# A change to a kernel

A Trainium2 kernel in Tile for eight cores. Each change is traced through the code before it is run; then its result is given, and at the end why.

## The inputs

From the reference program:

~~~python
kernel_name = 'mk_vit_tower_d1_tok_img1024_r4_765c38'
~~~

The reference program's inputs, by name, type and shape, before any split over the cores:

~~~text
x: bfloat16 [16, 3, 96, 96]
L0_tok_W: bfloat16 [256, 768]
L0_tok_b: bfloat16 [256]
L0_tok_class_token: bfloat16 [1, 1, 256]
L0_tok_pos_embedding: bfloat16 [1, 37, 256]
L0_attn_Wq: bfloat16 [256, 1024]
L0_attn_bq: bfloat16 [1024]
L0_attn_Wk: bfloat16 [256, 1024]
L0_attn_bk: bfloat16 [1024]
L0_attn_Wv: bfloat16 [256, 1024]
L0_attn_bv: bfloat16 [1024]
L0_attn_Wo: bfloat16 [1024, 256]
L0_attn_bo: bfloat16 [256]
L0_ffn_router_w: bfloat16 [256, 8]
L0_ffn_router_b: bfloat16 [8]
L0_ffn_w1: bfloat16 [8, 256, 1024]
L0_ffn_b1: bfloat16 [8, 1024]
L0_ffn_w2: bfloat16 [8, 1024, 256]
L0_ffn_b2: bfloat16 [8, 256]
~~~

## The kernel

This version passes the check below.

~~~python
import numpy as np
import ml_dtypes
import concourse.bass as bass
from concourse import mybir
BF = mybir.dt.bfloat16
F32 = mybir.dt.float32
AF = mybir.ActivationFunctionType
ALU = mybir.AluOpType
AX = mybir.AxisListType
ET = mybir.EngineType
ALL = ("core_a", "core_b", "hbm")
GROUPS = [list(range(8))]
T = 74
N = 37
CAP = 93
BIG = 512.0
C_SEL, C_TRI, C_IOTA, C_NI = 128, 256, 330, 426
C_END = 512
def input_shard_spec():
    return {
        "x": (ALL, None, None, None),
        "L0_ffn_w1": (ALL, None, None),
        "L0_ffn_b1": (ALL, None),
        "L0_ffn_w2": (ALL, None, None),
        "L0_ffn_b2": (ALL, None),
    }
def _consts():
    c = np.zeros((128, C_END), np.float32)
    c[:, 0:128] = np.eye(128)
    for n in range(T):
        i = n % N
        c[i, C_SEL + n] = 1.0
        c[37 if i == 0 else 38, C_SEL + n] = 1.0
    a = np.arange(T)
    c[:T, C_TRI:C_TRI + T] = (a[:, None] < a[None, :]) - BIG * np.eye(T)
    c[:, C_IOTA:C_IOTA + CAP] = np.arange(CAP)[None, :]
    for j in range(N):
        c[j, C_NI + j] = -1.0
        c[64 + j, C_NI + N + j] = -1.0
    return c.astype(ml_dtypes.bfloat16)
def kernel(tc, ins, outs):
    nc = tc.nc
    ins = {k: v[tuple(slice(None) for _ in v.shape)] for k, v in ins.items()}
    out = outs[0][:, :, :]
    consts = nc.inline_tensor(_consts(), name="cst")
    with (
        tc.sbuf_pool(name="sb", bufs=1) as sb,
        tc.psum_pool(name="pp", bufs=1) as pp,
        nc.allow_low_precision(reason="bf16 operands"),
        tc.manual_schedule(engines={ET.PE, ET.Activation, ET.DVE}),
    ):
        _body(tc, nc, ins, out, consts, sb, pp)
def _body(tc, nc, ins, out, consts, sb, pp):
    starters = {}
    keep = []
    def st(shape, dt, name):
        return sb.tile(shape, dt, name=name)
    def bank(slot, name, shape=(128, 512), dt=F32):
        keep.append(pp.tile(list(shape), dt, name=name, tag=f"bank{slot}", bufs=1))
        return keep[-1]
    def mm(o, lhsT, rhs, key):
        p0 = o.base_partition()
        q = tuple(range(p0 // 32, (p0 + o.shape[0] - 1) // 32 + 1))
        d = starters.setdefault(id(key), {})
        first = [x for x in q if x in d]
        assert len(first) in (0, len(q))
        nc.tensor.matmul(o, lhsT, rhs, start=not first, stop=True, skip_group_check=True)
        for x in q:
            d[x] = True
    xs = st([72, 768], BF, "xs")
    xr = st([72, 6, 128], BF, "xr")
    wn = st([128, 2, 768], BF, "wn")
    ca = st([128, C_TRI], BF, "ca")
    cb = st([128, C_END - C_TRI], BF, "cb")
    pb = st([128, 256], BF, "pb")
    wq = st([128, 2, 1024], BF, "wq")
    wk = st([128, 2, 1024], BF, "wk")
    wv = st([128, 2, 1024], BF, "wv")
    wo = st([128, 8, 256], BF, "wo")
    w1 = st([128, 2, 1024], BF, "w1")
    w2 = st([128, 8, 256], BF, "w2")
    rw = st([128, 2, 8], BF, "rw")
    bk = st([128, 128], BF, "bk")
    bv = st([128, 1024], BF, "bv")
    bq = st([128, 1024], BF, "bq")
    b1 = st([128, 1024], BF, "b1")
    bs = st([128, 520], BF, "bs")
    bo, b2, rb = bs[:, 0:256], bs[:, 256:512], bs[:, 512:520]
    def kxm(nm):
        a = ins[nm] if "attn" in nm else ins[nm][0]
        return a.rearrange("(c p) d -> p c d", p=128)
    nc.scalar.preload_act_table_set("natural_log_exp_and_others")
    nc.vector.memset(pb[:], 0.0)
    nc.sync.dma_start(out=xs[:], in_=ins["x"].rearrange("b c (g p) w -> (b c g) (p w)", p=8))
    nc.scalar.dma_start(out=ca[:], in_=consts[:, 0:C_TRI])
    nc.sync.dma_start(out=wn[:, 0], in_=ins["L0_tok_W"][0:128, :])
    nc.scalar.dma_start(out=wn[:, 1], in_=ins["L0_tok_W"][128:256, :])
    nc.sync.dma_start(out=pb[0:37, :], in_=ins["L0_tok_pos_embedding"][0])
    nc.scalar.dma_start(out=pb[38:39, :], in_=ins["L0_tok_b"].unsqueeze(0))
    nc.gpsimd.dma_start(out=pb[37:38, :], in_=ins["L0_tok_class_token"][0])
    ident = ca[:, 0:128]
    sel = ca[:, C_SEL:C_SEL + T]
    tri = cb[0:T, 0:T]
    iota = cb[:, C_IOTA - C_TRI:C_IOTA - C_TRI + CAP]
    negI = [cb[0:101, C_NI - C_TRI + b * N:C_NI - C_TRI + b * N + N] for b in range(2)]
    ones = st([128, 256], BF, "ones")
    nc.vector.memset(ones[:], 1.0)
    epsc = st([128, 1], F32, "epsc")
    nc.vector.memset(epsc[:], 1e-5)
    pT = st([128, 6, T], BF, "pT")
    nc.vector.memset(pT[:].rearrange("p k (b t) -> p k b t", b=2)[:, :, :, 0:1], 0.0)
    xnT = st([128, 2, 128], BF, "xnT")
    nc.vector.memset(xnT[:, :, N:64], 0.0)
    nc.vector.memset(bv[:], 0.0)
    nc.vector.memset(bk[:], 0.0)
    nc.vector.memset(bq[:], 0.0)
    fours = st([128, 64], BF, "fours")
    nc.vector.memset(fours[:], BIG / 128)
    c256 = st([128, 128], BF, "c256")
    nc.vector.memset(c256[:], 1.0 / 256)
    nc.vector.memset(bs[:], 0.0)
    pid = nc.vector.partition_id()
    nc.sync.dma_start(out=bv[0:1, :], in_=ins["L0_attn_bv"].unsqueeze(0))
    nc.scalar.dma_start(out=bk[0:8, :], in_=ins["L0_attn_bk"].rearrange("(c p) -> c p", p=128))
    nc.sync.dma_start(out=bq[0:1, :], in_=ins["L0_attn_bq"].unsqueeze(0))
    for hf in range(2):
        for w, nm in ((wk, "L0_attn_Wk"), (wq, "L0_attn_Wq")):
            nc.sync.dma_start(out=w[:, :, hf * 512:hf * 512 + 512], in_=kxm(nm)[:, :, hf * 512:hf * 512 + 512])
        nc.sync.dma_start(out=wv[:, :, hf * 512:hf * 512 + 512], in_=kxm("L0_attn_Wv")[:, :, hf * 512:hf * 512 + 512])
        if hf == 0:
            nc.sync.dma_start(out=cb[:], in_=consts[:, C_TRI:C_END])
    nc.sync.dma_start(out=wo[:], in_=kxm("L0_attn_Wo"))
    nc.sync.dma_start(out=w1[:], in_=kxm("L0_ffn_w1"))
    nc.sync.dma_start(out=w2[:], in_=kxm("L0_ffn_w2"))
    nc.gpsimd.dma_start(out=rw[:], in_=ins["L0_ffn_router_w"].rearrange("(c p) d -> p c d", p=128))
    nc.gpsimd.dma_start(out=rb[0:1, :], in_=ins["L0_ffn_router_b"].unsqueeze(0))
    nc.gpsimd.dma_start(out=bo[0:1, :], in_=ins["L0_attn_bo"].unsqueeze(0))
    nc.gpsimd.dma_start(out=b2[0:1, :], in_=ins["L0_ffn_b2"])
    def warm(o, n, cols=256):
        for _ in range(n):
            nc.tensor.matmul(o[:, 0:cols], ones[:, 0:128], ones[:, 0:cols], start=True, stop=True, skip_group_check=True)
    hps = [pp.tile([128, 512], F32, name=f"h{q}", bufs=1) for q in range(2)]
    hx = [hps[q][0:T, 0:128] for q in range(2)]
    cols = [slice(0, 128), slice(128, 256)]
    warm(hps[0], 10)
    xv = xs[:].rearrange("r (p w q) -> r w p q", p=8, w=6)
    xrv = xr[:].rearrange("r w (p q) -> r w p q", p=8)
    nc.vector.tensor_copy(xrv[:, 0:3], xv[:, 0:3])
    nc.vector.tensor_copy(xrv[:, 3:6], xv[:, 3:6])
    wT = st([128, 6, 256], BF, "wT")
    wps = {}
    def wtrans(dh):
        for q in range(2):
            wps[dh, q] = bank(2 + dh * 2 + q, f"wp{dh}{q}", (128, 3, 128), BF)
        for kt in range(6):
            nc.tensor.transpose(wps[dh, kt // 3][:, kt % 3, :], wn[:, dh, kt * 128:kt * 128 + 128], ident)
    def wevac(dh, q, eng):
        eng(wT[:, 3 * q:3 * q + 3, cols[dh]], wps[dh, q][:])
    xT = [bank(q, f"xT{q}", (128, 3, 72), BF) for q in range(2)]
    for gw in range(6):
        nc.tensor.transpose(xT[gw // 3][:, gw % 3, :], xr[:, gw, :], ident[0:72, 0:72])
    for q in range(2):
        for b in range(2):
            for half in range(2):
                o = pT[:].rearrange("p (c hf) t -> p c hf t", hf=2)[:, :, half, b * N + 1:b * N + 37].rearrange("p c (g w) -> p c g w", w=6)[:, :, :, q * 3:q * 3 + 3]
                i = xT[q][:].rearrange("p w (b c g h) -> p b h c g w", b=2, c=3, h=2)[:, b, half]
                (nc.vector.tensor_copy, nc.scalar.copy)[q](o, i)
    wtrans(0)
    wevac(0, 0, nc.scalar.copy)
    wevac(0, 1, nc.vector.tensor_copy)
    wtrans(1)
    wevac(1, 0, nc.scalar.copy)
    wevac(1, 1, nc.vector.tensor_copy)
    nc.vector.memset(b1[:], 0.0)
    nc.gpsimd.dma_start(out=b1[0:1, :], in_=ins["L0_ffn_b1"])
    warm(hps[0], 1, 256)
    for q in range(2):
        mm(hx[q], sel, pb[:, cols[q]], hps[q])
        for kt in range(6):
            mm(hx[q], pT[:, kt, :], wT[:, kt, cols[q]], hps[q])
    def stats(tag, stt=None):
        mv = st([T, 2], F32, "mv" + tag)
        lv = st([T, 1], F32, "lv" + tag)
        rs = st([T, 1], F32, "rs" + tag)
        if stt is None:
            stt = st([T, 2, 6], F32, "stt" + tag)
            for q in range(2):
                nc.vector.bn_stats(stt[:, q], hx[q])
        nc.vector.bn_aggr(mv[:], stt[:])
        nc.scalar.activation(lv[:], mv[:, 1:2], AF.Ln, bias=epsc[0:T, :])
        nc.scalar.activation(rs[:], lv[:], AF.Exp, scale=-0.5)
        return mv, rs
    q_ps = [bank(2, "q0"), bank(4, "q1")]
    v_ps = [bank(3, "v0"), bank(5, "v1")]
    biasT = st([128, 24], F32, "biasT")
    rwf = st([128, 2, 8], F32, "rwf")
    rwc = st([128, 2, 2, 8], BF, "rwc")
    xm = st([T, 256], BF, "xm")
    xn = st([T, 256], BF, "xn")
    mv, rs = stats("a")
    for hf in range(2):
        mm(v_ps[hf][0:101, :], ones[:, 0:101], bv[:, hf * 512:hf * 512 + 512], v_ps[hf])
    btb = bank(0, "btb")
    mm(btb[:, 0:8], bk[:], ident[:, 0:8], btb)
    for q in range(2):
        mm(btb[:, 8:16], c256[:], rw[:, q, :], btb)
    for hf in range(2):
        for c4 in range(4):
            c = hf * 4 + c4
            mm(q_ps[hf][:, c4 * T:c4 * T + T], bq[:, c * 128:c * 128 + 128], ones[:, 0:T], q_ps[hf])
    mm(btb[:, 16:24], ones[:, 0:128], rb, btb)
    nc.scalar.copy(biasT[:], btb[:, 0:24])
    warm(bank(1, "wa"), 3)
    for q in range(2):
        nc.vector.tensor_scalar(xm[:, cols[q]], hx[q], mv[:, 0:1], None, op0=ALU.subtract)
    for q in range(2):
        nc.vector.tensor_scalar(xn[:, cols[q]], xm[:, cols[q]], rs[:], None, op0=ALU.mult)
    xo = xnT[:].rearrange("p q (b t) -> p q b t", b=2)[:, :, :, 0:N]
    for q in range(2):
        tpq = bank(q, f"tp{q}", (128, T), BF)
        nc.tensor.transpose(tpq[:], xn[:, cols[q]], ident[0:T, 0:T])
        i = tpq[:].rearrange("p (b t) -> p b t", b=2)
        if q == 0:
            nc.scalar.copy(xo[:, q], i)
        else:
            nc.vector.tensor_copy(xo[:, q], i)
    qT = st([128, 8, T], BF, "qT")
    kT = st([128, 8, T], BF, "kT")
    v = st([128, 1024], BF, "v")
    aT = st([128, 8, T], BF, "aT")
    MW = (64, 37)
    pt = {}
    k_ps = [None, None]
    def qk(hf, which, lo=0, hi=4):
        w = (wq, wk)[which]
        if which == 1 and lo == 0:
            k_ps[hf] = bank(hf, f"k{hf}")
        ps = (q_ps, k_ps)[which][hf]
        for q in range(2):
            for c4 in range(lo, hi):
                c = hf * 4 + c4
                mm(ps[:, c4 * T:c4 * T + T], w[:, q, c * 128:c * 128 + 128], xo[:, q], ps)
        s = slice(hf * 4 + lo, hf * 4 + hi)
        i = ps[:, lo * T:hi * T].rearrange("p (c t) -> p c t", t=T)
        if which == 0:
            nc.scalar.copy(qT[:, s, :], i)
        else:
            nc.vector.tensor_tensor(kT[:, s, :], i, biasT[:, s].unsqueeze(2).to_broadcast([128, hi - lo, T]), op=ALU.add)
    def vmm(hf, eng):
        ps = v_ps[hf]
        s = slice(hf * 512, hf * 512 + 512)
        for q in range(2):
            mm(ps[0:101, :], xnT[:, q, 0:101], wv[:, q, s], ps)
        eng(v[0:101, s], ps[0:101, :])
    sb_ps = {}
    def scores(hf, lo=0, hi=4):
        if lo == 0:
            for par in range(2):
                sb_ps[hf, par] = bank(((2, 0), (4, 1))[hf][par], f"s{hf}{par}")
        for which in range(2):
            for c4 in range(lo, hi):
                c = hf * 4 + c4
                for b in range(2):
                    for par in range(2):
                        r0 = par * 64
                        l, r = (qT, kT) if which == 0 else (kT, qT)
                        ps = sb_ps[hf, par]
                        mm(ps[b * 64:b * 64 + MW[b], which * 256 + c4 * N:which * 256 + c4 * N + N], l[r0:r0 + 64, c, b * N:b * N + MW[b]], r[r0:r0 + 64, c, b * N:b * N + N], ps)
    ms = {}
    def rowmax(hf):
        for par in range(2):
            m = ms[hf, par] = st([128, 4], BF, f"m{hf}{par}")
            nc.vector.tensor_reduce(m[0:101, :], sb_ps[hf, par][0:101, 0:4 * N].rearrange("p (c j) -> p c j", c=4), axis=AX.X, op=ALU.max)
    def probs(hf, par):
        ps = sb_ps[hf, par]
        for c4 in range(4):
            for b in range(2):
                mm(ps[b * 64:b * 64 + MW[b], 256 + c4 * N:256 + c4 * N + N], ms[hf, par][0:101, c4:c4 + 1].to_broadcast([101, MW[b]]), negI[b], ps)
        p = pt[hf, par] = st([128, 4 * N], BF, f"p{hf}{par}")
        nc.scalar.activation(p[0:101, :], ps[0:101, 256:256 + 4 * N], AF.Exp)
    o_ps = {}
    ld = {}
    rd = {}
    def values(hf, par):
        if par == 0:
            for b in range(2):
                o_ps[hf, b] = bank(((3, 2), (0, 5))[hf][b], f"o{hf}{b}")
        r0 = par * 64
        for b in range(2):
            mm(o_ps[hf, b][r0:r0 + 64, 256:256 + 4 * N], ones[b * 64:b * 64 + N, 0:64], pt[hf, par][b * 64:b * 64 + N, :], o_ps[hf, b])
        for c4 in range(4):
            hd = (hf * 4 + c4) * 2 + par
            for b in range(2):
                mm(o_ps[hf, b][r0:r0 + 64, c4 * N:c4 * N + N], v[b * 64:b * 64 + N, hd * 64:hd * 64 + 64], pt[hf, par][b * 64:b * 64 + N, c4 * N:c4 * N + N], o_ps[hf, b])
    def logden(hf):
        for b in range(2):
            ld[hf, b] = st([128, 4 * N], F32, f"ld{hf}{b}")
            nc.scalar.activation(ld[hf, b][:], o_ps[hf, b][:, 256:256 + 4 * N], AF.Ln)
    def norm(hf):
        for b in range(2):
            rd[hf, b] = st([128, 4 * N], F32, f"rd{hf}{b}")
            nc.scalar.activation(rd[hf, b][:], ld[hf, b][:], AF.Exp, scale=-1.0)
            nc.vector.tensor_tensor(aT[:, hf * 4:hf * 4 + 4, b * N:b * N + N], o_ps[hf, b][:, 0:4 * N].rearrange("p (c i) -> p c i", c=4), rd[hf, b][:].rearrange("p (c i) -> p c i", c=4), op=ALU.mult)
    qk(0, 1)
    qk(0, 0)
    qk(1, 1)
    qk(1, 0)
    vmm(0, nc.scalar.copy)
    scores(0)
    scores(1)
    rowmax(0)
    rowmax(1)
    vmm(1, nc.vector.tensor_copy)
    for hf in range(2):
        for par in range(2):
            probs(hf, par)
    values(0, 0)
    values(0, 1)
    logden(0)
    nc.vector.tensor_tensor(rwf[:], rw[:], biasT[:, 8:16].unsqueeze(1).to_broadcast([128, 2, 8]), op=ALU.subtract)
    nc.vector.tensor_copy(rwc[:, 0], rwf[:])
    nc.vector.tensor_tensor(rwc[:, 1], rwf[:], rwc[:, 0], op=ALU.subtract)
    values(1, 0)
    values(1, 1)
    norm(0)
    logden(1)
    for q in range(2):
        mm(hx[q], ones[:, 0:T], bo[:, cols[q]], hps[q])
    for c in range(4):
        for q in range(2):
            mm(hx[q], aT[:, c, :], wo[:, c, cols[q]], hps[q])
    warm(bank(1, "wc"), 1)
    norm(1)
    for q in range(2):
        for c in range(4, 8):
            mm(hx[q], aT[:, c, :], wo[:, c, cols[q]], hps[q])
    hb = st([T, 256], BF, "hb")
    hbT = st([128, 2, T], BF, "hbT")
    xm2 = st([T, 256], BF, "xm2")
    stt = st([T, 2, 6], F32, "sttb")
    lg = bank(3, "lg")
    b2b = st([CAP, 256], F32, "b2b")
    mm(lg[0:CAP, 256:512], ones[:, 0:CAP], b2, "b2")
    tp2 = [bank(2, "tp2a", (128, T), BF), bank(1, "tp2b", (128, T), BF)]
    for q in range(2):
        nc.vector.bn_stats(stt[:, q], hx[q])
        nc.scalar.copy(hb[:, cols[q]], hx[q])
        nc.tensor.transpose(tp2[q][:], hb[:, cols[q]], ident[0:T, 0:T])
        warm(bank(4, f"wx{q}"), (1, 3)[q])
    mv, rs = stats("b", stt)
    nmu = st([T, 1], F32, "nmu")
    nc.vector.tensor_scalar(nmu[:], mv[:, 0:1], -1.0, None, op0=ALU.mult)
    nc.vector.tensor_copy(hbT[:, 0], tp2[0][:])
    nc.vector.tensor_scalar(xm2[:, cols[0]], hx[0], mv[:, 0:1], None, op0=ALU.subtract)
    nc.vector.tensor_copy(hbT[:, 1], tp2[1][:])
    for q in range(2):
        for k in range(2):
            mm(lg[0:T, 0:8], hbT[:, q, :], rwc[:, k, q, :], lg)
    lgt = st([T, 8], F32, "lgt")
    nc.vector.scalar_tensor_tensor(lgt[:], lg[0:T, 0:8], rs[:], biasT[0:T, 16:24], op0=ALU.mult, op1=ALU.add)
    xb = st([T, 256], BF, "xb")
    nb = st([T, 1], F32, "nb")
    nc.scalar.activation(nb[:], nmu[:], AF.Copy, scale=rs[:])
    nc.scalar.activation(xb[:, cols[1]], hx[1], AF.Identity, bias=nb[:], scale=rs[:])
    nc.scalar.activation(xb[:, cols[0]], xm2[:, cols[0]], AF.Copy, scale=rs[:])
    m8 = st([T, 8], F32, "m8")
    nc.vector.max(m8[:], lgt[:])
    mask = st([T, 8], BF, "mask")
    nc.vector.tensor_scalar(mask[:], lgt[:], m8[:, 1:2], None, op0=ALU.is_ge)
    xall = st([T, 8, 256], BF, "xall")
    mall = st([T, 8, 8], BF, "mall")
    with tc.collective(replica_groups=GROUPS, shared_outs=[mall[:], xall[:]], sems=2) as cc:
        s0, s1 = cc.sems
        cc.remote_dma_broadcast_einops(mall[:], mask[:], remote_sem=s0, repeat="R p f -> S p R f")
        cc.remote_dma_broadcast_einops(xall[:], xb[:], remote_sem=s1, repeat="R p f -> S p R f")
        cc.wait_inc(s0, 16, acquire=[mall[:]])
        cc.wait_inc(s1, 16, acquire=[xall[:]])
    nm = st([T, 1], F32, "nm")
    nc.vector.tensor_scalar(nm[:], m8[:, 0:1], -1.0, None, op0=ALU.mult)
    ge = st([T, 8], F32, "ge")
    gs = st([T, 1], F32, "gs")
    nc.scalar.activation(ge[:], lgt[:], AF.Exp, bias=nm[:], accum_out=gs[:])
    nc.scalar.preload_act_table(AF.Gelu)
    gr = st([T, 1], F32, "gr")
    nc.vector.reciprocal(gr[:], gs[:])
    gw = st([T, 8], F32, "gw")
    nc.vector.tensor_scalar(gw[:], ge[:], gr[:], None, op0=ALU.mult)
    nc.vector.tensor_copy(b2b[0:CAP, :], lg[0:CAP, 256:512])
    key = bank(0, "key")
    fs = [bank(4, "f0"), bank(5, "f1"), bank(2, "f2")]
    def fbias(c):
        f = fs[c // 2]
        mm(f[:, (c % 2) * CAP:(c % 2) * CAP + CAP], b1[:, c * 128:c * 128 + 128], ones[:, 0:CAP], f)
    for c in range(6):
        fbias(c)
    kv = key[0:T, 0:64]
    mm(kv, ones[:, 0:T], fours[:], key)
    warm(bank(1, "we"), 5)
    mf = mall[:].rearrange("p r e -> p (r e)")
    mm(kv, tri, mf, key)
    for s in range(1, 8):
        mm(key[0:T, 8 * s:64], ones[0:T, 0:T], mf[:, 0:64 - 8 * s], key)
    k3 = kv.rearrange("p (r e) -> p r e", e=8)
    ke = st([T, 8], F32, "ke")
    ko = st([T, 8], F32, "ko")
    nc.vector.tensor_copy(ke[:].unsqueeze(2), k3[:, :, bass.ds(pid, 1)])
    S = st([T, 8, CAP], BF, "S")
    for r, n in ((0, 4), (4, 3)):
        nc.vector.tensor_tensor(S[:, r:r + n, :], iota[0:T].unsqueeze(1).to_broadcast([T, n, CAP]), k3[:, r:r + n, bass.ds(pid, 1)].to_broadcast([T, n, CAP]), op=ALU.is_equal)
    nc.gpsimd.tensor_scalar(S[:, 7, :], iota[0:T, :], ke[:, 7:8], None, op0=ALU.is_equal)
    nc.vector.tensor_copy(ko[:].unsqueeze(1), k3[:, bass.ds(pid, 1), :])
    warm(bank(3, "wf"), 3)
    xg = [bank(3, "xg0"), bank(1, "xg1")]
    for r in range(8):
        for dc in range(2):
            mm(xg[dc][:, 0:CAP], xall[:, r, dc * 128:dc * 128 + 128], S[:, r, :], xg[dc])
    fs.append(bank(0, "f3"))
    for c in (6, 7):
        fbias(c)
    xgT = st([128, 2, CAP], BF, "xgT")
    nc.vector.tensor_copy(xgT[:, 0, :], xg[0][:, 0:CAP])
    nc.scalar.copy(xgT[:, 1, :], xg[1][:, 0:CAP])
    eo = [bank(3, "eo0"), bank(1, "eo1")]
    hT = st([128, 8, CAP], BF, "hT")
    for c2 in range(4):
        f = fs[c2]
        for j in range(2):
            c = c2 * 2 + j
            for q in range(2):
                mm(f[:, j * CAP:j * CAP + CAP], w1[:, q, c * 128:c * 128 + 128], xgT[:, q, :], f)
        nc.scalar.activation(hT[:, c2 * 2:c2 * 2 + 2, :].rearrange("p c t -> p (c t)"), f[:, 0:2 * CAP], AF.Gelu)
    So = st([T, 8, CAP], BF, "So")
    for e in range(8):
        nc.vector.tensor_scalar(So[:, e, :], iota[0:T, :], ko[:, e:e + 1], gw[:, e:e + 1], op0=ALU.is_equal, op1=ALU.mult)
    sp = bank(4, "sot", (128, 8, T), BF)
    SoT = st([CAP, 8, T], BF, "SoT")
    for c, q in [(c, q) for c in range(6) for q in range(2)] + [(6, 0), (7, 0), (6, 1), (7, 1)]:
        mm(eo[q][0:CAP, 0:128], hT[:, c, :], w2[:, c, cols[q]], eo[q])
    eb = st([CAP, 2, 128], BF, "eb")
    for q in range(2):
        nc.vector.tensor_tensor(eb[:, q], eo[q][0:CAP, 0:128], b2b[0:CAP, cols[q]], op=ALU.add)
    for e in range(8):
        nc.tensor.transpose(sp[0:CAP, e, :], So[:, e, :], ident[0:T, 0:T])
    nc.vector.tensor_copy(SoT[:], sp[0:CAP])
    oall = [st([CAP, 8, 128], BF, f"oall{q}") for q in range(2)]
    with tc.collective(replica_groups=GROUPS, shared_outs=[oall[0][:], oall[1][:]], sems=2) as cc:
        for q in range(2):
            cc.remote_dma_broadcast_einops(oall[q][:], eb[:, q], remote_sem=cc.sems[q], repeat="R p f -> S p R f")
        for q in range(2):
            cc.wait_inc(cc.sems[q], 16, acquire=[oall[q][:]])
    warm(bank(4, "wg"), 5)
    fo = [st([T, 128], BF, f"fo{q}") for q in range(2)]
    for q in range(2):
        for e in range(8):
            mm(hx[q], SoT[:, e, :], oall[q][:, e, :], hps[q])
        if q == 0:
            nc.vector.tensor_copy(fo[q][:], hx[q])
        else:
            nc.scalar.copy(fo[q][:], hx[q])
    fall = st([T, 8, 256], BF, "fall")
    with tc.collective(replica_groups=GROUPS, shared_outs=[fall[:]], sems=2) as cc:
        for q in range(2):
            cc.remote_dma_broadcast_einops(fall[:, :, q * 128:q * 128 + 128], fo[q][:], remote_sem=cc.sems[q], repeat="R p f -> S p R f")
        for q in range(2):
            cc.wait_inc(cc.sems[q], 16, acquire=[fall[:, :, q * 128:q * 128 + 128]])
    nc.sync.dma_start(out=out.rearrange("b n d -> (b n) d").rearrange("(r p) d -> p r d", p=T), in_=fall[:])
~~~

## The check

Each version is built for the chip and then run in the instruction-level simulator with its race detector on. The run must end, and the outputs must be finite and agree with the reference within bounds. A version can fail by a data race, a semaphore race, a deadlock, NaN or inf, wrong values, a read of memory that it has not written, or a refusal by the build. The simulator fills memory that was never written with NaN and refuses most reads of bytes that still belong to an earlier tile. Tile gives a tile its slot at its first write; tiles of one tag take their slots in the order in which the code first writes them, while other ready work may be reordered; a deadlock over slots is found when the kernel is built. The race detector takes semaphore waits and drains, with what follows from them, as order. Queue order serves between TensorE's matmuls and transposes, except in the row-tile case below; on another engine it does not order a compute instruction's write after an earlier compute instruction's read, whatever the distance. It also counts as data races, when nothing orders them, two engines on one PSUM bank and 32-partition quadrant, reads included; two matmuls from different row tiles of one tiling mode into one bank and quadrant; and two Pool instructions in which different Q7 cores both read or both write the same 16 partitions, the cores being counted from each operand's start partition. A wait on an engine's compute instruction covers its earlier compute instructions. Most reads of SBUF or PSUM bytes last written under another tensor's name are refused, padding included.

## Change 1, to the kernel above

~~~diff
--- before.py
+++ after.py
@@ -102,7 +102,7 @@
     sel = ca[:, C_SEL:C_SEL + T]
     tri = cb[0:T, 0:T]
     iota = cb[:, C_IOTA - C_TRI:C_IOTA - C_TRI + CAP]
-    negI = [cb[0:101, C_NI - C_TRI + b * N:C_NI - C_TRI + b * N + N] for b in range(2)]
+    negI = [cb[b * 64:b * 64 + N, C_NI - C_TRI + b * N:C_NI - C_TRI + b * N + N] for b in range(2)]
     ones = st([128, 256], BF, "ones")
     nc.vector.memset(ones[:], 1.0)
     epsc = st([128, 1], F32, "epsc")
@@ -126,6 +126,7 @@
     for hf in range(2):
         for w, nm in ((wk, "L0_attn_Wk"), (wq, "L0_attn_Wq")):
             nc.sync.dma_start(out=w[:, :, hf * 512:hf * 512 + 512], in_=kxm(nm)[:, :, hf * 512:hf * 512 + 512])
+    for hf in range(2):
         nc.sync.dma_start(out=wv[:, :, hf * 512:hf * 512 + 512], in_=kxm("L0_attn_Wv")[:, :, hf * 512:hf * 512 + 512])
         if hf == 0:
             nc.sync.dma_start(out=cb[:], in_=consts[:, C_TRI:C_END])
@@ -224,8 +225,9 @@
             nc.scalar.copy(xo[:, q], i)
         else:
             nc.vector.tensor_copy(xo[:, q], i)
-    qT = st([128, 8, T], BF, "qT")
-    kT = st([128, 8, T], BF, "kT")
+    HC = 4 * N
+    qT = st([128, 8 * T + 32], BF, "qT")
+    kT = st([128, 8 * T], BF, "kT")
     v = st([128, 1024], BF, "v")
     aT = st([128, 8, T], BF, "aT")
     MW = (64, 37)
@@ -241,96 +243,100 @@
                 c = hf * 4 + c4
                 mm(ps[:, c4 * T:c4 * T + T], w[:, q, c * 128:c * 128 + 128], xo[:, q], ps)
         s = slice(hf * 4 + lo, hf * 4 + hi)
-        i = ps[:, lo * T:hi * T].rearrange("p (c t) -> p c t", t=T)
+        sT = slice((hf * 4 + lo) * T, (hf * 4 + hi) * T)
+        i = ps[:, lo * T:hi * T]
         if which == 0:
-            nc.scalar.copy(qT[:, s, :], i)
+            nc.scalar.copy(qT[:, sT], i)
         else:
-            nc.vector.tensor_tensor(kT[:, s, :], i, biasT[:, s].unsqueeze(2).to_broadcast([128, hi - lo, T]), op=ALU.add)
+            nc.vector.tensor_tensor(kT[:, sT].rearrange("p (c t) -> p c t", t=T), i.rearrange("p (c t) -> p c t", t=T), biasT[:, s].unsqueeze(2).to_broadcast([128, hi - lo, T]), op=ALU.add)
     def vmm(hf, eng):
         ps = v_ps[hf]
         s = slice(hf * 512, hf * 512 + 512)
         for q in range(2):
             mm(ps[0:101, :], xnT[:, q, 0:101], wv[:, q, s], ps)
         eng(v[0:101, s], ps[0:101, :])
-    sb_ps = {}
-    def scores(hf, lo=0, hi=4):
-        if lo == 0:
-            for par in range(2):
-                sb_ps[hf, par] = bank(((2, 0), (4, 1))[hf][par], f"s{hf}{par}")
-        for which in range(2):
-            for c4 in range(lo, hi):
-                c = hf * 4 + c4
-                for b in range(2):
-                    for par in range(2):
-                        r0 = par * 64
-                        l, r = (qT, kT) if which == 0 else (kT, qT)
-                        ps = sb_ps[hf, par]
-                        mm(ps[b * 64:b * 64 + MW[b], which * 256 + c4 * N:which * 256 + c4 * N + N], l[r0:r0 + 64, c, b * N:b * N + MW[b]], r[r0:r0 + 64, c, b * N:b * N + N], ps)
+    S_ps = {}
+    def scores(hf, which):
+        ps = S_ps[hf, which] = bank(((0, 2), (1, 4))[hf][which], f"s{hf}{which}")
+        for c4 in range(4):
+            c = hf * 4 + c4
+            for b in range(2):
+                for par in range(2):
+                    r0 = par * 64
+                    g = b if which else b ^ par
+                    l, r = (kT, qT) if which else (qT, kT)
+                    t0 = c * T + b * N
+                    mm(ps[g * 64:g * 64 + MW[g], par * HC + c4 * N:par * HC + c4 * N + N], l[r0:r0 + 64, t0:t0 + MW[g]], r[r0:r0 + 64, t0:t0 + N], ps)
     ms = {}
     def rowmax(hf):
-        for par in range(2):
-            m = ms[hf, par] = st([128, 4], BF, f"m{hf}{par}")
-            nc.vector.tensor_reduce(m[0:101, :], sb_ps[hf, par][0:101, 0:4 * N].rearrange("p (c j) -> p c j", c=4), axis=AX.X, op=ALU.max)
-    def probs(hf, par):
-        ps = sb_ps[hf, par]
+        m = ms[hf] = st([128, 8], BF, f"m{hf}")
+        nc.vector.tensor_reduce(m[0:101, :], S_ps[hf, 0][0:101, 0:2 * HC].rearrange("p (c j) -> p c j", j=N), axis=AX.X, op=ALU.max)
+    pt = {}
+    def probs(hf):
+        ps = S_ps[hf, 1]
         for c4 in range(4):
             for b in range(2):
-                mm(ps[b * 64:b * 64 + MW[b], 256 + c4 * N:256 + c4 * N + N], ms[hf, par][0:101, c4:c4 + 1].to_broadcast([101, MW[b]]), negI[b], ps)
-        p = pt[hf, par] = st([128, 4 * N], BF, f"p{hf}{par}")
-        nc.scalar.activation(p[0:101, :], ps[0:101, 256:256 + 4 * N], AF.Exp)
+                for par in range(2):
+                    g = b ^ par
+                    mm(ps[b * 64:b * 64 + MW[b], par * HC + c4 * N:par * HC + c4 * N + N], ms[hf][g * 64:g * 64 + N, par * 4 + c4:par * 4 + c4 + 1].to_broadcast([N, MW[b]]), negI[g], ps)
+        p = pt[hf] = st([128, 2 * HC], BF, f"p{hf}")
+        nc.scalar.activation(p[0:101, :], ps[0:101, 0:2 * HC], AF.Exp)
     o_ps = {}
+    d_ps = {}
     ld = {}
     rd = {}
-    def values(hf, par):
-        if par == 0:
+    def denominators(hf):
+        ps = d_ps[hf] = bank(hf, f"d{hf}")
+        for b in range(2):
+            for par in range(2):
+                mm(ps[par * 64:par * 64 + 64, b * HC:b * HC + HC], ones[b * 64:b * 64 + N, 0:64], pt[hf][b * 64:b * 64 + N, par * HC:par * HC + HC], ps)
+        ld[hf] = st([128, 2 * HC], F32, f"ld{hf}")
+        nc.scalar.activation(ld[hf][:], ps[:, 0:2 * HC], AF.Ln)
+    def values(hf):
+        ps = o_ps[hf] = bank((3, 5)[hf], f"o{hf}")
+        for c4 in range(4):
             for b in range(2):
-                o_ps[hf, b] = bank(((3, 2), (0, 5))[hf][b], f"o{hf}{b}")
-        r0 = par * 64
-        for b in range(2):
-            mm(o_ps[hf, b][r0:r0 + 64, 256:256 + 4 * N], ones[b * 64:b * 64 + N, 0:64], pt[hf, par][b * 64:b * 64 + N, :], o_ps[hf, b])
-        for c4 in range(4):
-            hd = (hf * 4 + c4) * 2 + par
-            for b in range(2):
-                mm(o_ps[hf, b][r0:r0 + 64, c4 * N:c4 * N + N], v[b * 64:b * 64 + N, hd * 64:hd * 64 + 64], pt[hf, par][b * 64:b * 64 + N, c4 * N:c4 * N + N], o_ps[hf, b])
-    def logden(hf):
-        for b in range(2):
-            ld[hf, b] = st([128, 4 * N], F32, f"ld{hf}{b}")
-            nc.scalar.activation(ld[hf, b][:], o_ps[hf, b][:, 256:256 + 4 * N], AF.Ln)
-    def norm(hf):
-        for b in range(2):
-            rd[hf, b] = st([128, 4 * N], F32, f"rd{hf}{b}")
-            nc.scalar.activation(rd[hf, b][:], ld[hf, b][:], AF.Exp, scale=-1.0)
-            nc.vector.tensor_tensor(aT[:, hf * 4:hf * 4 + 4, b * N:b * N + N], o_ps[hf, b][:, 0:4 * N].rearrange("p (c i) -> p c i", c=4), rd[hf, b][:].rearrange("p (c i) -> p c i", c=4), op=ALU.mult)
+                for par in range(2):
+                    hd = (hf * 4 + c4) * 2 + par
+                    mm(ps[par * 64:par * 64 + 64, b * HC + c4 * N:b * HC + c4 * N + N], v[b * 64:b * 64 + N, hd * 64:hd * 64 + 64], pt[hf][b * 64:b * 64 + N, par * HC + c4 * N:par * HC + c4 * N + N], ps)
+    def norm(hf, parts):
+        rd[hf] = st([128, 2 * HC], F32, f"rd{hf}")
+        n = 2 // parts
+        for k in range(parts):
+            s = slice(k * n * HC, (k + 1) * n * HC)
+            nc.scalar.activation(rd[hf][:, s], ld[hf][:, s], AF.Exp, scale=-1.0)
+            o = aT[:, hf * 4:hf * 4 + 4, :].rearrange("p c (b i) -> p b c i", b=2)[:, k * n:k * n + n]
+            nc.vector.tensor_tensor(o, o_ps[hf][:, s].rearrange("p (b c i) -> p b c i", b=n, c=4), rd[hf][:, s].rearrange("p (b c i) -> p b c i", b=n, c=4), op=ALU.mult)
+    nc.vector.memset(qT[:, 8 * T:], 0.0)
     qk(0, 1)
     qk(0, 0)
     qk(1, 1)
     qk(1, 0)
+    scores(0, 0)
+    rowmax(0)
+    scores(0, 1)
     vmm(0, nc.scalar.copy)
-    scores(0)
-    scores(1)
-    rowmax(0)
+    scores(1, 0)
     rowmax(1)
+    scores(1, 1)
+    probs(0)
     vmm(1, nc.vector.tensor_copy)
-    for hf in range(2):
-        for par in range(2):
-            probs(hf, par)
-    values(0, 0)
-    values(0, 1)
-    logden(0)
+    probs(1)
+    values(0)
+    denominators(0)
     nc.vector.tensor_tensor(rwf[:], rw[:], biasT[:, 8:16].unsqueeze(1).to_broadcast([128, 2, 8]), op=ALU.subtract)
     nc.vector.tensor_copy(rwc[:, 0], rwf[:])
     nc.vector.tensor_tensor(rwc[:, 1], rwf[:], rwc[:, 0], op=ALU.subtract)
-    values(1, 0)
-    values(1, 1)
-    norm(0)
-    logden(1)
+    norm(0, 1)
+    denominators(1)
+    values(1)
     for q in range(2):
         mm(hx[q], ones[:, 0:T], bo[:, cols[q]], hps[q])
     for c in range(4):
         for q in range(2):
             mm(hx[q], aT[:, c, :], wo[:, c, cols[q]], hps[q])
-    warm(bank(1, "wc"), 1)
-    norm(1)
+    warm(bank(4, "wc"), 1)
+    norm(1, 2)
     for q in range(2):
         for c in range(4, 8):
             mm(hx[q], aT[:, c, :], wo[:, c, cols[q]], hps[q])
@@ -346,7 +352,7 @@
         nc.vector.bn_stats(stt[:, q], hx[q])
         nc.scalar.copy(hb[:, cols[q]], hx[q])
         nc.tensor.transpose(tp2[q][:], hb[:, cols[q]], ident[0:T, 0:T])
-        warm(bank(4, f"wx{q}"), (1, 3)[q])
+        warm(bank(0, f"wx{q}"), (1, 3)[q])
     mv, rs = stats("b", stt)
     nmu = st([T, 1], F32, "nmu")
     nc.vector.tensor_scalar(nmu[:], mv[:, 0:1], -1.0, None, op0=ALU.mult)
~~~

### Trace

**Step 1. Hunks in order.**
- `negI`: from 101-row views of `cb` to 37-row views starting at partition 0 or 64.
- Weight loads: both `wv` halves and `cb` now follow all four `wk`/`wq` halves on the sync queue.
- `qT` becomes flat `[128, 624]`, `kT` flat `[128, 592]`; `HC = 148`.
- `qk` writes flat slices `sT`.
- `scores(hf, which)`: one bank per (hf, which) instead of per (hf, par): banks 0, 2 for hf 0 and 1, 4 for hf 1. Rows are `g * 64`, columns `par * HC + c4 * N`.
- `rowmax`: one reduce into `ms[hf]`, `[128, 8]`. `probs`: one exp over 296 columns.
- `denominators`: new bank `d{hf}` (tags 0, 1). `values`: one bank per hf (3, 5), both batches side by side. `norm(hf, parts)`.
- Call order altered; memset of the `qT` tail; `wc` moves to bank 4 and `wx` to bank 0.

**Step 2. `negI` and the max subtraction.** Does `probs` subtract the right maximum? `scores(hf, 0)` puts batch b, parity par at rows `g * 64` with `g = b ^ par`. `ms[hf]` column `par * 4 + c4`, rows `g * 64 .. +37`, then holds that batch's row maxima. `_consts` sets `c[j, C_NI + j] = -1.0` and `c[64 + j, C_NI + N + j] = -1.0`, so `negI[g]` is a 37x37 negated identity on the same partitions as the `ms` slice. Output column n receives `-ms[g*64+n]` on every row. For b=1, par=1, g is 0 and rows 0..36 are taken: batch 1's maxima. The arithmetic agrees.

**Step 3. Loads.** `cb` is first used in `probs(0)`; its DMA writes the whole tile, and Tile makes the matmul wait for it. `wv` arrives later, which costs only time. Nothing is wrong here.

**Step 4. Bounds and first writes of `qT`.** The widest read is `l[r0:r0 + 64, t0:t0 + MW[g]]` with g = 0.
- c=0, b=0: columns 0..63.
- c=3, b=1, par=1 (g=0): t0 = 222+37 = 259, columns 259..322. Columns 296..322 belong to c=4, written by `qk(1, 0)`, which comes before `scores(0, 0)`.
- c=7, b=1, par=1: t0 = 555, columns 555..618. Columns 592..618 come from `nc.vector.memset(qT[:, 8 * T:], 0.0)`, which covers 592..623.

For `kT`, g equals b, so the width is 64 only from b=0: 518+64 = 582, and 555+37 = 592 at the end. All reads are inside written bytes. The surplus rows 37..63 stay finite and are dropped by the 37-row slices.

**Step 5. Flags in `mm`.** Outputs have either 64 rows (quadrants 0, 1) or 37 rows from 64 (quadrants 2, 3), so the assertion sees 0 or all. The first write in each pair of quadrants clears the bits, and later ones reach disjoint columns, so they overwrite. The mask columns of `probs` were written by `scores(hf, 1)`, so they accumulate. In program order the values come out right.

**Step 6. Slots.**
- Bank 0: tp0, k0, s00, d0, wx0, wx1, key. s00 waits for the `kT` add of k0, d0 for `rowmax(0)`, wx0 for the `Ln` of d0.
- Bank 1: k1, s10, d1, tp2b.
- Bank 2: q0, s01, tp2a. Bank 4: q1, s11, wc.
- Banks 3 and 5: v0, o0, lg and v1, o1. o0 waits for `vmm(0)`, o1 for `vmm(1)`.

Each predecessor's last reader stands earlier in the code than the successor's first write, so no cycle forms.

**Step 7. Row tiles in `scores(0, 0)`.** The bank is now shared by both parities. Do two row tiles write one bank and quadrant? The stationary operand is `l[r0:r0 + 64, ...]` with r0 = 0 or 64, K = 64, so the row tile is 0 or 64 in a 64-row mode. At c4 = 0 the four matmuls into bank 0 are:
- b0 par0: row tile 0, g=0, quadrants 0-1, columns 0..36.
- b0 par1: row tile 64, g=1, quadrants 2-3, columns 148..184.
- b1 par0: row tile 0, g=1, quadrants 2-3, columns 0..36.
- b1 par1: row tile 64, g=0, quadrants 0-1, columns 148..184.

The first two are on a diagonal and share no quadrant. The third writes quadrants 2-3 from row tile 0 directly after the second wrote them from row tile 64. The fourth does the same in quadrants 0-1 against the first. A middle trip (c4 = 2) and the last (c4 = 3) repeat the pattern. Disjoint columns do not help: the Trainium skill's PSUM page says different row tiles cannot access one bank at the same time, and measured collisions went by bank and quadrant, with error 1004 from four fp32 columns up; 37 are written here.

**Step 8. Is there any order between them?** Nothing but TensorE queue order lies between the second and third matmul: both operands are ready, and no other engine touches the bank until `rowmax(0)`. The check's statement excepts row tiles from queue order. The Trainium skill's tensor-engine page describes matmuls on different row groups as running concurrently, starting about 4 ns apart and finishing in program order, which is no separation in time. The removed code used `ps = sb_ps[hf, par]`, which kept each row tile of the scores in its own bank; that separation is gone.

**Step 9. The other new banks.**
- `scores(hf, 1)` has `g = b`, so b0 par0 (row tile 0) and b0 par1 (row tile 64) hit quadrants 0-1 of bank 2 back to back. The swap by `b ^ par` is not even present.
- `probs`: the row tile is `g * 64` and the output `b * 64`; par 0 and par 1 of one b collide in the same way.
- `denominators`: `ones[b * 64:b * 64 + N, 0:64]` gives row tiles 0 and 64, both into `ps[par * 64:par * 64 + 64, ...]` of bank d.
- `values` uses `v[b * 64:b * 64 + N, ...]` into one `o_ps[hf]`. The earlier form had `o_ps[hf, b]`, one bank per row tile.

The conflict is therefore present in `scores`, `probs`, `denominators` and `values`.

**Step 10. Remaining places.** `norm` with parts 1 or 2 writes `aT` for both batches, from columns `b * HC + c4 * N`, matching `values`. The column extent of 296 fp32 fits one 512-column bank. The `Ln` reads all 128 partitions, which the two par halves fill. These close.

**Step 11. Weighing.** Values, bounds, first writes and slots hold in program order, and no operand was found to be illegal. The one fault is the sharing of a bank and quadrant by row tiles 0 and 64, met first at the third matmul of `scores(0, 0)` and independent of the schedule, since only the TensorE queue lies between the pair. The forecast is a data race, reported as a PSUM bank conflict between two matmuls.

Verdict before the run: it fails with a data race (chance of passing: 5 in 100).

### Result

The version failed with a data race.

~~~text
concourse.bass_interp.WorkerRaceCondition: Worker process crashed during simulation: 1 (exit code 1), 2 (exit code 1), 3 (exit code 1), 4 (exit code 1), 5 (exit code 1), 6 (exit code 1), 7 (exit code 1), 8 (exit code 1)
Worker 1 raised bass_rust.PsumBankConflict: PSUM bank conflict (core 0): PE WRITE(s00_323) and the earlier PE WRITE(s00_323) both use PSUM bank 2, partitions 64-95, and nothing orders them: the earlier instruction is PE instruction #192 and engine PE is only synchronized with PE instructions through #156. PSUM collision: two Tensor Engine matmuls from different row tiles (stationary operands at SBUF partitions 64 and 0, tiling mode 64x64) write the same PSUM bank quadrant (partitions 64-100 and 64-100) without ordering. The PE array runs different row tiles of one tiling mode concurrently; on  [cut]
Prior Instruction I-325 :  PE Matmult out=[dt.float32@s00_323_set+32916:[[512, 37], [1, 37]]] in=[dt.bfloat16@kT_281_set+37888:[[592, 64], [1, 37]], dt.bfloat16@qT_280_set+39936:[[624, 64], [1, 37]]] start_tensor_calc=True stop_tensor_calc=True tile_size=(64, 64) tile_position=(64, 64) ldweights=False  layer=timed_kernel
Current Instruction I-326 :  PE Matmult out=[dt.float32@s00_323_set+32768:[[512, 37], [1, 37]]] in=[dt.bfloat16@kT_281_set+37:[[592, 64], [1, 37]], dt.bfloat16@qT_280_set+37:[[624, 64], [1, 37]]] start_tensor_calc=False stop_tensor_calc=True tile_size=(64, 64) tile_position=(0, 64) ldweights=False  layer=timed_kernel
Prior Instruction Traceback:
File "kernel.py", line 52, in kernel
_body(tc, nc, ins, out, consts, sb, pp)
File "kernel.py", line 315, in _body
scores(0, 0)
File "kernel.py", line 269, in scores
mm(ps[g * 64:g * 64 + MW[g], par * HC + c4 * N:par * HC + c4 * N + N], l[r0:r0 + 64, t0:t0 + MW[g]], r[r0:r0 + 64, t0:t0 + N], ps
~~~

## Trying a fix

Steps 7 to 9 found this: I-325 at `tile_position=(64, 64)` and I-326 at `(0, 64)` both write partitions 64-100 of `s00`. Each parity must keep its own row tile and quadrants through scores, `probs`, `denominators` and `values`, so `v` must be stored by parity too.

~~~diff
--- before.py
+++ after.py
@@ -201,5 +201,7 @@
     mv, rs = stats("a")
     for hf in range(2):
-        mm(v_ps[hf][0:101, :], ones[:, 0:101], bv[:, hf * 512:hf * 512 + 512], v_ps[hf])
+        for b in range(2):
+            for par in range(2):
+                mm(v_ps[hf][par * 64:par * 64 + (64, N)[par], b * 256:b * 256 + 256], ones[:, 0:(64, N)[par]], bv[:, hf * 512:hf * 512 + 512].rearrange("p (c r d) -> p r c d", c=4, r=2)[:, par], v_ps[hf])
     btb = bank(0, "btb")
     mm(btb[:, 0:8], bk[:], ident[:, 0:8], btb)
@@ -228,5 +230,5 @@
     HC = 4 * N
     qT = st([128, 8 * T + 32], BF, "qT")
-    kT = st([128, 8 * T], BF, "kT")
+    kT = st([128, 8 * T + 32], BF, "kT")
     v = st([128, 1024], BF, "v")
     aT = st([128, 8, T], BF, "aT")
@@ -254,5 +256,7 @@
         s = slice(hf * 512, hf * 512 + 512)
         for q in range(2):
-            mm(ps[0:101, :], xnT[:, q, 0:101], wv[:, q, s], ps)
+            for b in range(2):
+                for par in range(2):
+                    mm(ps[par * 64:par * 64 + N, b * 256:b * 256 + 256], xnT[:, q, b * 64:b * 64 + N], wv[:, q, s].rearrange("p (c r d) -> p r c d", c=4, r=2)[:, par], ps)
         eng(v[0:101, s], ps[0:101, :])
     S_ps = {}
@@ -264,8 +268,8 @@
                 for par in range(2):
                     r0 = par * 64
-                    g = b if which else b ^ par
+                    g = par
                     l, r = (kT, qT) if which else (qT, kT)
                     t0 = c * T + b * N
-                    mm(ps[g * 64:g * 64 + MW[g], par * HC + c4 * N:par * HC + c4 * N + N], l[r0:r0 + 64, t0:t0 + MW[g]], r[r0:r0 + 64, t0:t0 + N], ps)
+                    mm(ps[g * 64:g * 64 + MW[g], b * HC + c4 * N:b * HC + c4 * N + N], l[r0:r0 + 64, t0:t0 + MW[g]], r[r0:r0 + 64, t0:t0 + N], ps)
     ms = {}
     def rowmax(hf):
@@ -278,6 +282,5 @@
             for b in range(2):
                 for par in range(2):
-                    g = b ^ par
-                    mm(ps[b * 64:b * 64 + MW[b], par * HC + c4 * N:par * HC + c4 * N + N], ms[hf][g * 64:g * 64 + N, par * 4 + c4:par * 4 + c4 + 1].to_broadcast([N, MW[b]]), negI[g], ps)
+                    mm(ps[par * 64:par * 64 + MW[par], b * HC + c4 * N:b * HC + c4 * N + N], ms[hf][par * 64:par * 64 + N, b * 4 + c4:b * 4 + c4 + 1].to_broadcast([N, MW[par]]), negI[par], ps)
         p = pt[hf] = st([128, 2 * HC], BF, f"p{hf}")
         nc.scalar.activation(p[0:101, :], ps[0:101, 0:2 * HC], AF.Exp)
@@ -290,5 +293,5 @@
         for b in range(2):
             for par in range(2):
-                mm(ps[par * 64:par * 64 + 64, b * HC:b * HC + HC], ones[b * 64:b * 64 + N, 0:64], pt[hf][b * 64:b * 64 + N, par * HC:par * HC + HC], ps)
+                mm(ps[par * 64:par * 64 + 64, b * HC:b * HC + HC], ones[par * 64:par * 64 + N, 0:64], pt[hf][par * 64:par * 64 + N, b * HC:b * HC + HC], ps)
         ld[hf] = st([128, 2 * HC], F32, f"ld{hf}")
         nc.scalar.activation(ld[hf][:], ps[:, 0:2 * HC], AF.Ln)
@@ -298,6 +301,6 @@
             for b in range(2):
                 for par in range(2):
-                    hd = (hf * 4 + c4) * 2 + par
-                    mm(ps[par * 64:par * 64 + 64, b * HC + c4 * N:b * HC + c4 * N + N], v[b * 64:b * 64 + N, hd * 64:hd * 64 + 64], pt[hf][b * 64:b * 64 + N, par * HC + c4 * N:par * HC + c4 * N + N], ps)
+                    v0 = hf * 512 + b * 256 + c4 * 64
+                    mm(ps[par * 64:par * 64 + 64, b * HC + c4 * N:b * HC + c4 * N + N], v[par * 64:par * 64 + N, v0:v0 + 64], pt[hf][par * 64:par * 64 + N, b * HC + c4 * N:b * HC + c4 * N + N], ps)
     def norm(hf, parts):
         rd[hf] = st([128, 2 * HC], F32, f"rd{hf}")
@@ -309,4 +312,5 @@
             nc.vector.tensor_tensor(o, o_ps[hf][:, s].rearrange("p (b c i) -> p b c i", b=n, c=4), rd[hf][:, s].rearrange("p (b c i) -> p b c i", b=n, c=4), op=ALU.mult)
     nc.vector.memset(qT[:, 8 * T:], 0.0)
+    nc.vector.memset(kT[:, 8 * T:], 0.0)
     qk(0, 1)
     qk(0, 0)
~~~

Row tile 0 now writes only quadrants 0-1 and row tile 64 only quadrants 2-3, while the merged banks, `rowmax` and `Exp` remain. Bias fills rows 0 to 63, so the `v` evacuation reads written bytes. The widest `kT` read ends at 555 + 64 = 619, inside 624. Strided `wv` and `bv` operands are the new risk, but `xo[:, q]` is already a three-dimensional operand. A fault hidden later in attention remains possible. Chance of passing: 87 in 100.

The patched version passed the check.

The run confirms that the merged banks pass once parity fixes row tile and quadrants; no run tested the hunks alone, and the patched version was not run on a chip. It cures the fault. It gives up the `b ^ par` placement and splits each `v` matmul and its bias into four. "Each parity must keep" is too strong: separate banks, as before the change, also serve. `nc.vector.memset(xnT[:, :, N:64], 0.0)` now has no reader and could go.

## Why change 1 failed

The deciding rule is in the check's statement and in the Trainium skill's PSUM page: different row tiles of one tiling mode may not write one bank and quadrant unordered. The first kernel's `sb_ps[hf, par]` and `o_ps[hf, b]` kept the tiles in separate banks, and its `probs` used 101-row operands. The hazard is real on a chip too: that page measured the collision error for pairs as wide as these.

The trace in hindsight. The forecast was right. Step 7 decided it: its second and third matmuls into s00 are the reported pair, and step 8 denied them any order but the queue's. Step 5's list of outputs is too short: with par=1, `denominators` and `values` write 64 rows from partition 64 (quadrants 2, 3). Its conclusion stands, because the assertion still sees none or all of that pair and the columns are disjoint. The recounts of step 4 hold: `qT` reads reach column 618 of 624, and `kT` reads end at 592. The first run settles the pair in `scores(0, 0)`. The further collisions of step 9, in `scores(hf, 1)`, `probs`, `denominators` and `values`, were not reached, since the simulation stopped first; the code supports them, and the patched version has none of them, because it gives each parity its own row tile and quadrants.

To carry over. When matmul outputs are regrouped into fewer PSUM banks, list for each bank and quadrant the start partition of every stationary operand; two different row tiles of one tiling mode there need an order other than the TensorE queue, even for disjoint columns.
